# A change to a kernel

A Trainium2 kernel in raw Bass. Each change is traced through the code before it is run; then its result is given, and at the end why.

## The inputs

From the reference program:

~~~python
kernel_name = 'mk_gnn_preln_d2_gnn_r8_21e7b8'
~~~

The reference program's inputs, by name, type and shape:

~~~text
x: float32 [12500, 256]
src: int32 [200000]
dst: int32 [200000]
edge_weight: float32 [200000]
edge_weight1: float32 [200000, 1]
L0_gnn_weight: float32 [256, 256]
L1_gnn_Wq: float32 [256, 256]
L1_gnn_bq: float32 [256]
L1_gnn_Wk: float32 [256, 256]
L1_gnn_bk: float32 [256]
L1_gnn_Wv: float32 [256, 256]
L1_gnn_bv: float32 [256]
L1_gnn_Wo: float32 [256, 256]
L1_gnn_bo: float32 [256]
~~~

## The kernel

This version passes the check below. Parts that the changes do not touch are left out, as marked.

~~~python
from contextlib import ExitStack
import numpy as np
import concourse.bass as bass
from concourse import mybir
P = 128
N = 12500
E = 200000
D = 256
NH = 8
NB = 98
NLAST = N - (NB - 1) * P
T = 1563
J = T + NB - 1
# ... lines 14 to 25 stand in the diff
AX = mybir.AxisListType
class Engine:
    def __init__(self, sem):
        self.sem = sem
        self.count = 0
        self.todo = []
        self.seen = {}
    def waits(self, tokens):
        for t in tokens:
            if t is None:
                continue
            sem, value = t
            if self.seen.get(id(sem), 0) < value:
                self.seen[id(sem)] = value
                self.todo.append(lambda e, sem=sem, value=value: e.wait_ge(sem, value))
    def op(self, fn, *tokens):
        self.waits(tokens)
        self.count += 1
        sem = self.sem
        self.todo.append(lambda e: fn(e).then_inc(sem, 1))
        return (sem, self.count)
    def do(self, fn, *tokens):
        self.waits(tokens)
        self.todo.append(fn)
class Slot:
# ... lines 51 to 53 left out
    def dma(self, eng, fn, *tokens):
        eng.waits(tokens)
        self.count += 16
        sem = self.sem
        eng.todo.append(lambda e: fn(e).then_inc(sem, 16))
# ... lines 59 to 62 left out
def build(nc, x, src, dst, edge_weight, weight, Wq, bq, Wk, bk, Wv, bv, Wo, bo, out, dump=None):
    def dram(name, shape, dt=F32):
        return nc.dram_tensor(name, shape, dt, kind="Internal").ap()
    fields = dram("fields", (JP, 5 * P))
    starts = dram("starts", (JP, P))
    dvec = dram("dvec", (8, JP))
    ivec = dram("ivec", (8, JP), I32)
# ... lines 70 to 75 left out
    kvt = dram("kvt", (NB * P, KVW))
    qt = dram("qt", (NB * P, D))
    x1t = dram("x1t", (NB * P, D))
    with ExitStack() as top:
        top.enter_context(nc.allow_non_contiguous_dma(reason="vectors of one element per partition"))
        def mksem(name):
            return top.enter_context(nc.semaphore(name))
        def sb(stack, name, shape, dt=F32):
            return stack.enter_context(nc.sbuf_tensor(name, shape, dt))
        psum = [top.enter_context(nc.psum_tensor(f"ps{i}", [P, 512], F32)) for i in range(8)]
# ... lines 86 to 95 left out
        def phase(name, program, slots, kept=always):
            with ExitStack() as stack:
                eng = {k: Engine(mksem(f"{name}_{k}")) for k in ("pe", "dve", "act", "pool", "sp")}
                slot = {}
                used = [0, 0]
                for k, n in slots.items():
                    q = k in by_pool
                    while len(kept[q]) < used[q] + n:
                        kept[q].append(Slot(mksem(f"{name}_dma{int(q)}_{len(kept[q])}")))
                    slot[k] = kept[q][used[q]:used[q] + n]
                    used[q] += n
                program(stack, eng, slot)
                block = stack.enter_context(nc.Block())
                for key, deco in (("pe", block.tensor), ("dve", block.vector), ("act", block.scalar),
                                  ("pool", block.gpsimd), ("sp", block.sync)):
                    def run(e, todo=eng[key].todo):
                        for fn in todo:
                            fn(e)
                    deco(run)
        def four(kept, e, name):
            if "regs" not in kept:
                kept["regs"] = [e.alloc_register(f"{name}{i}") for i in range(4)]
            return kept["regs"]
        def bcast(ap, n):
            return ap.rearrange("p (a b) -> p a b", a=1).to_broadcast([P, n, ap.shape[-1]])
# ... lines 121 to 127 left out
        def histogram(stack, en, keyT, ready, name, more=None):
            pe, dve = en["pe"], en["dve"]
            hot = sb(stack, f"hot{name}", [P, 3, W, P], BF16)
            C = sb(stack, f"C{name}", [P, JP])
# ... lines 132 to 148 left out
            scan = None
            for k in range(4):
                n = min(512, T - 512 * k)
                first = scan is None
                scan = dve.op(lambda e, k=k, n=n, first=first: e.tensor_tensor_scan(
# ... lines 154 to 169 left out
        def ranks(stack, en, keyT, ready, name):
            dve = en["dve"]
            C, _, _, t_C = histogram(stack, en, keyT, ready, name)
# ... lines 173 to 180 left out
            def one(t):
# ... lines 182 to 184 left out
            def two(t):
# ... lines 186 to 226 left out
        def start(stack, en, sl):
# ... lines 228 to 232 left out
            ds = sb(stack, "ds", [P, 1])
# ... lines 234 to 236 left out
            t1 = dve.op(lambda e: e.tensor_scalar(ident[:, :], inti[:, :], 0.0, None, ALU.is_equal), a)
# ... lines 238 to 258 left out
            sp.waits([c.token for c in sl["cp"]])
        phase("start", start, {"cp": 3, "ld": 3})
        def sort_pass(k):
            def program(stack, en, sl):
# ... lines 263 to 300 left out
                done = [s.token for s in sl["sc"]]
# ... lines 302 to 313 left out
                sp.waits(done)
# ... lines 315 to 318 left out
        def prep(stack, en, sl):
# ... lines 320 to 380 left out
            for q in (pe, dve, act, pool, sp):
                q.waits([dt, t_fields, prev[0], prev[1]])
            first.close()
            crow = sb(stack, "crow", [P, 13, P])
            def stats():
# ... lines 386 to 391 left out
                for b in range(NB):
                    act.op(lambda e, b=b: e.activation(h[:, b, :], h[:, b, :], ACT.Relu, bias=sc[:, 2, b:b + 1],
                                                       scale=sc[:, 1, b:b + 1]), (dve.sem, dve.count))
# ... lines 395 to 405 left out
            sp.waits([dt, gen.token])
# ... lines 407 to 414 left out
        def l0a(stack, en, sl):
# ... lines 416 to 418 left out
            NT = 20
# ... lines 420 to 426 left out
            with ExitStack() as pre:
                tidx = sb(pre, "tidx", [P, 13], I32)
                bbc = sb(pre, "bbc", [P, JP])
                dl = sb(pre, "dl0", [P, JP])
                si = sb(pre, "si", [P, JP], I32)
                fg = sb(pre, "fg", [P, 2, 5 * P])
# ... lines 433 to 436 left out
                fgfree = [None] * 2
                psfree = [None] * 4
# ... lines 439 to 462 left out
                b4 = dve.op(lambda e: e.tensor_copy(si[:, :], sT[:, :]), psfree[2])
                b4 = dve.op(lambda e: e.tensor_scalar(si[:, :], si[:, :], 7, None, ALU.logical_shift_right), b4)
                b5 = dve.op(lambda e: e.tensor_copy(sdig[:, :], si[:, :]), b4)
            for q in (pe, dve, act, pool, sp):
                q.waits([b3, b5, *psfree, *fgfree, g])
            Ob = sb(stack, "Ob0", [P, 2, W, P], BF16)
            Os = sb(stack, "Os0", [P, 2, W, P], BF16)
            OT = sb(stack, "OT0", [P, NT, P])
# ... lines 471 to 482 left out
            tb = gen.dma(sp, lambda e: e.dma_start(basebc[:, :], bvec.to_broadcast([P, P])), g)
# ... lines 484 to 492 left out
            obtok, ostok, otok, hetok, hedone, rktok, scaled, ranked = ({} for _ in range(8))
# ... lines 494 to 497 left out
            def onehots(w):
                n = min(W, J - w * W)
                j0 = w * W
                obtok[w] = dve.op(lambda e: e.tensor_tensor(
                    Ob[:, w % 2, 0:n, :], bcast(iotab[:, :], n), rows_of(dloc[:, j0:j0 + n]), ALU.is_equal),
                    otok.get((j0 - W) // 4 - 1))
                ostok[w] = dve.op(lambda e: e.tensor_tensor(
                    Os[:, w % 2, 0:n, :], bcast(iotab[:, :], n), rows_of(sdig[:, j0:j0 + n]), ALU.is_equal),
                    ranked.get(j0 - W - 1))
            def columns(j):
                if j >= J:
                    return
                psb = psum[0][:, :].bitcast(BF16)
                w = j // W
                for i in range(4):
                    t = pe.op(lambda e, i=i: e.transpose(psb[:, i * P:(i + 1) * P], Ob[:, w % 2, j % W + i, :],
                                                         identb[:, :]), obtok[w], bank[0])
                bank[0] = otok[j // 4] = act.op(lambda e: e.copy(
                    OT[:, j % NT:j % NT + 4, :], psb[:, 0:4 * P].rearrange("p (j n) -> p j n", n=P)), t,
                    hedone.get(j - NT + 3))
            def products(j):
                if j % 4 == 0:
                    m = min(4, J - j)
                    def ld(e):
                        r = four(vals, e, "l0a")
                        e.load(r[:m], brow[0:1, j:j + m])
                        vals["v"] = [e.snap(x, min_val=0, max_val=NB - 1) for x in r[:m]]
# ... lines 525 to 532 left out
            def weigh(j):
                k = 1 + j % 3
                scaled[j] = bank[k] = act.op(lambda e: e.activation(mt[:, j % NM, 0:D], psum[k][:, 0:D], ACT.Copy,
                                                                    scale=wT[:, j:j + 1]),
# ... lines 537 to 541 left out
                if j % W == W - 1 or j == J - 1:
                    w = j // W
                    n = j % W + 1
                    j0 = w * W
# ... lines 546 to 565 left out
            pool.waits(mfree)
            sp.waits([dt, t_z])
        phase("l0a", l0a, {"gen": 1, "gen2": 1, "fg": 2, "cg": 2, "ms": 3 * W})
        hstack.close()
        def l0b(stack, en, sl):
            pe, dve, act, pool, sp = (en[k] for k in ("pe", "dve", "act", "pool", "sp"))
            (gen,) = sl["gen"]
            acc = sb(stack, "acc0", [P, NB, D])
# ... lines 574 to 590 left out
            O = sb(part, "O1", [P, 2, W, P])
# ... lines 592 to 611 left out
            ofree = [None] * 2
            vs, vd = {}, {}
            mtok, otok, ptok = {}, {}, {}
            S = {"acc": None}
            sp.waits([g])
            dve.waits([az, k])
            def load(w):
                for j in range(w * W, min(J, (w + 1) * W)):
                    if j % 4 == 0:
                        n = min(4, J - j)
                        def lds(e, j=j, n=n):
                            r = four(vs, e, "l0s")
                            e.load(r[:n], rows[0:1, 0, j:j + n])
                            vs["v"] = [e.snap(x, min_val=0, max_val=T - 1) for x in r[:n]]
                        sp.do(lds)
                    mtok[j] = sl["m"][j % NM].dma(sp, lambda e, j=j: e.dma_start(
                        mt[:, j % NM, :], msgs[bass.ds(vs["v"][j % 4] * P, P), :]), mfree[j % NM])
            def onehots(w):
                if w >= NW:
                    return
                j0 = w * W
                n = min(W, J - j0)
                s0 = j0 % NM
                a = dve.op(lambda e: e.tensor_tensor(sl8[:, w % 2, 0:n], mt[:, s0:s0 + n, D], bbc[:, j0:j0 + n],
                                                     ALU.subtract), *[mtok[j] for j in range(j0, j0 + n)])
                otok[w] = dve.op(lambda e: e.tensor_tensor(
                    O[:, w % 2, 0:n, :], bcast(iota[:, :], n), rows_of(sl8[:, w % 2, 0:n]), ALU.is_equal),
                    a, ofree[w % 2])
# ... lines 640 to 646 left out
            def add(j):
                if j % 4 == 0:
                    n = min(4, J - j)
                    def ld(e):
                        r = four(vd, e, "l0d")
                        e.load(r[:n], rows[0:1, 1, j:j + n])
                        vd["v"] = [e.snap(x, min_val=0, max_val=NB - 1) for x in r[:n]]
                    dve.do(ld)
                def fn(e):
                    t = acc[:, bass.ds(vd["v"][j % 4], 1), :].rearrange("p a b -> p (a b)")
                    return e.tensor_tensor(t, t, psum[j % 4][:, 0:D], ALU.add)
                S["acc"] = bank[j % 4] = dve.op(fn, ptok.pop(j), S["acc"])
# ... lines 659 to 669 left out
            for q in (pe, dve, act, pool, sp):
                q.waits([last, t_w, bt, *t_wt, *mfree])
# ... lines 672 to 687 left out
            def x_product(b):
                for f in range(2):
                    m[b] = pe.op(lambda e, f=f: e.matmul(psum[b % 4][:, 0:D], lhsT=acc[:, b, f * P:(f + 1) * P],
                                                         rhs=wts[:, f, :], start=(f == 0), stop=(f == 1)), bank[b % 4])
            def x_add(b):
                a[b] = bank[b % 4] = xfree[b % NX] = dve.op(lambda e: e.tensor_tensor(
                    acc[:, b, :], xt[:, b % NX, :], psum[b % 4][:, 0:D], ALU.add), m[b], l[b])
            def x_stats(b):
                sfree[b % 4] = dve.op(lambda e: e.bn_stats(stt[:, b % 4, :], acc[:, b, :]), a[b], sfree[b % 4])
                sl["st"][b % 4].dma(sp, lambda e: e.dma_start(x1t[b * P:(b + 1) * P, :], acc[:, b, :]), a[b],
# ... lines 698 to 700 left out
            pipeline([x_load, lambda b: None, lambda b: None, x_product, x_add, x_stats, x_aggr], NB)
            nrm = norm_all(dve, act, mv, sc, epst, *sfree, t_eps)
            NY = 3
# ... lines 704 to 706 left out
            kvo = sb(stack, "kvo", [P, NY, KVW])
# ... lines 708 to 712 left out
            ofree = [None] * NY
            def h_norm(b):
                s = b % NY
                hd[b] = act.op(lambda e: e.activation(ht[:, s, :], acc[:, b, :], ACT.Relu, bias=sc[:, 2, b:b + 1],
                                                      scale=sc[:, 1, b:b + 1]), nrm, hfree[s])
            def h_turn(b):
# ... lines 719 to 724 left out
                cp[b] = bank[k] = act.op(lambda e: e.copy(hT[:, b % NY, :], psum[k][:, 0:D]), tr[b], hTfree[b % NY])
# ... lines 726 to 737 left out
            def h_out(b):
                s = b % NY
                k, k2 = 2 + b % 2, 4 + b % 3
                a1 = bank[k] = dve.op(lambda e: e.tensor_tensor(qo[:, s, :], psum[k][:, 0:D], bias[:, 0, :], ALU.add),
                                      qm[b], ofree[s])
                dve.op(lambda e: e.tensor_tensor(kvo[:, s, 0:D], psum[k2][:, 0:D], bias[:, 1, :], ALU.add),
                       km[b], t_one)
                a3 = bank[k2] = dve.op(lambda e: e.tensor_tensor(
                    kvo[:, s, D:KVW].rearrange("p (h d) -> p h d", h=NH)[:, :, 0:32],
                    psum[k2][:, D:2 * D].rearrange("p (h d) -> p h d", h=NH),
                    bias[:, 2, :].rearrange("p (h d) -> p h d", h=NH), ALU.add))
                o = sl["qo"][s]
                o.dma(sp, lambda e: e.dma_start(qt[b * P:(b + 1) * P, :], qo[:, s, :]), a1)
                ofree[s] = o.dma(sp, lambda e: e.dma_start(kvt[b * P:(b + 1) * P, :], kvo[:, s, :]), a3)
            pipeline([h_norm, h_turn, h_products, h_out], NB)
            sp.waits(ofree + [q.token for q in sl["st"]])
        phase("l0b", l0b, {"gen": 1, "m": 3 * W, "w": 3, "x": 6, "st": 4, "qo": 3})
        def l1(stack, en, sl):
            pe, dve, act, pool, sp = (en[k] for k in ("pe", "dve", "act", "pool", "sp"))
            (gen,) = sl["gen"]
            acc = sb(stack, "acc2", [P, NB, NH, 33])
# ... lines 759 to 771 stand in the diff
                tidx = sb(pre, "tidx2", [P, 13], I32)
                same = sb(pre, "same", [P, JP + 1])
                tmp = sb(pre, "tmpI", [P, JP], I32)
                dl = sb(pre, "dl", [P, JP])
                fg = sb(pre, "fg2", [P, 2, 5 * P])
                g = gen.dma(sp, lambda e: e.dma_start(tidx[:, :], ivec[0:1, :].rearrange("a (c p) -> p (a c)", p=P)))
                g = gen.dma(sp, lambda e: e.dma_start(same[:, 1:JP + 1], dvec[3:4, :].to_broadcast([P, JP])))
                fgfree = [None] * 2
                psfree = [None] * 2
                for c in range(13):
                    s = c % 2
                    lf = sl["fg"][s].dma(pool, lambda e, c=c, s=s: e.indirect_dma_start(
                        fg[:, s, :], None, fields, bass.IndirectOffsetOnAxis(ap=tidx[:, c:c + 1], axis=0)),
                        g, fgfree[s])
                    for i, (dstt, k) in enumerate(((dl, 1), (sI, 0), (FT, 3), (LT, 4))):
                        a = pe.op(lambda e, i=i, s=s, k=k: e.transpose(psum[i % 2][:, 0:P],
                                                                       fg[:, s, k * P:(k + 1) * P], ident[:, :]),
                                  lf, psfree[i % 2])
# ... lines 790 to 798 stand in the diff
                    fgfree[s] = a
                a = dve.op(lambda e: e.scalar_tensor_tensor(
                    out=dloc[:, :], in0=same[:, 1:JP + 1], scalar=-float(P), in1=dl[:, :], op0=ALU.mult,
                    op1=ALU.add), psfree[0], psfree[1], g)
                m = dve.op(lambda e: e.memset(same[:, 0:1], -1.0), g)
                t = dve.op(lambda e: e.tensor_copy(tmp[:, :], same[:, 1:JP + 1]), g)
                r0 = dve.op(lambda e: e.tensor_copy(irow[0:1, :], tmp[0:1, :]), t)
# ... lines 806 to 822 stand in the diff
            PM = sb(stack, "PM", [64, P])
            PL = sb(stack, "PL", [P, W, 9])
            absent = sb(stack, "absent", [P, W])
            val = sb(stack, "val", [P, NH, W])
            D0 = sb(stack, "D0", [P, 2, NH, W])
# ... lines 828 to 837 stand in the diff
            dve.waits([az])
            kvfree = [None] * NK
            ofree = [None] * NOF
# ... lines 841 to 848 stand in the diff
            S = {"carry": t_carry, "d0": t_d0}
            def onehots(w):
                n = min(W, J - w * W)
                j0 = w * W
                obtok[w] = dve.op(lambda e: e.tensor_tensor(
                    Ob[:, w % 2, 0:n, :], bcast(iotab[:, :], n),
                    dloc[:, j0:j0 + n].rearrange("p (j a) -> p j a", a=1).to_broadcast([P, n, P]), ALU.is_equal),
                    obfree[w % 2])
            def columns(j):
                if j >= J:
                    return
                psb = psum[0][:, :].bitcast(BF16)
                w = j // W
                for i in range(4):
                    t = pe.op(lambda e, i=i: e.transpose(psb[:, i * P:(i + 1) * P], Ob[:, w % 2, j % W + i, :],
                                                         identb[:, :]), obtok[w], S.get("otp"))
                S["otp"] = otok[j // 4] = act.op(lambda e: e.copy(
                    OT[:, j % NT:j % NT + 4, :], psb[:, 0:4 * P].rearrange("p (j n) -> p j n", n=P)), t,
                    metok.get((j - NT) // W))
            def gather(j):
                if j < J:
                    kvtok[j] = sl["kv"][j % NK].dma(pool, lambda e: e.indirect_dma_start(
                        kv[:, j % NK, :], None, kvt, bass.IndirectOffsetOnAxis(ap=sI[:, j:j + 1], axis=0)),
                        kvfree[j % NK])
            def queries(j):
                if j >= J:
                    return
                if j % 4 == 0:
                    m = min(4, J - j)
                    def lds(e):
                        r = four(vs, e, "l1s")
                        e.load(r[:m], irow[0:1, j:j + m])
                        vs["b"] = [e.snap(x, min_val=0, max_val=NB - 1) for x in r[:m]]
                        r = four(vs.setdefault("B", {}), e, "l1t")
                        e.load(r[:m], irow[32:33, j:j + m])
                        vs["s"] = [e.snap(x, min_val=0, max_val=NQ - 1) for x in r[:m]]
                        r = four(vs.setdefault("C", {}), e, "l1u")
                        e.load(r[:m], irow[64:65, j:j + m])
                        vs["n"] = [e.snap(x, min_val=0, max_val=1) for x in r[:m]]
                    sp.do(lds)
                qtok[j] = sl["q"][j % NQ].dma(sp, lambda e: e.dma_start(
# ... lines 890 to 943 stand in the diff
                        act.waits([ofree[(j0 + i) % NOF]])
                        oftok[j0 + i] = None
                    o = act.op(lambda e, k=k, m=m: e.copy(Of[:, (j0 + k) % NOF:(j0 + k) % NOF + m, :],
                                                          Ob[:, w % 2, k:k + m, :]), obtok[w])
# ... lines 948 to 976 stand in the diff
                    ab = dve.op(lambda e: e.memset(val[:, :, :], 0.0), ab)
                yield
                v = dve.op(lambda e: e.tensor_tensor(
                    val[:, :, 0:n], v9[:, 0:n, 0:NH].rearrange("p j h -> p h j"), bcast(absent[:, 0:n], NH),
                    ALU.add), ab, S.get("scan"))
# ... lines 982 to 989 stand in the diff
                    val[:, :, :].rearrange("p a b -> p (a b)"), 0.0, ALU.add, ALU.max), v, d1)
                yield
                r = S["scan"] = dve.op(lambda e: e.tensor_tensor_scan(
                    ref[:, :, :].rearrange("p a b -> p (a b)")[:, ::-1],
# ... lines 994 to 1006 stand in the diff
                S["carry"] = dve.op(lambda e: e.tensor_copy(carry[:, :], ref[:, :, n - 1]), al)
# ... lines 1008 to 1086 stand in the diff
            wot = kv[:, 1:2, 0:2 * D].rearrange("p a (b d) -> p (a b) d", b=2)
            bias = kv[:, 2, 0:D]
            l = w[0].dma(sp, lambda e: e.dma_start(wraw, Wo.rearrange("(a p) d -> p a d", p=P)), *kvfree)
            bt = w[1].dma(sp, lambda e: e.dma_start(
                bias, bo.rearrange("(a d) -> a d", a=1).to_broadcast([P, D])))
            c = None
            for a in range(2):
                for b in range(2):
                    t = pe.op(lambda e, a=a, b=b: e.transpose(psum[0][:, 0:P], wraw[:, a, b * P:(b + 1) * P],
                                                              ident[:, :]), l, c, S["otp"])
                    c = act.op(lambda e, a=a, b=b: e.copy(wot[:, b, a * P:(a + 1) * P], psum[0][:, 0:P]), t,
                               *kvfree)
            t_wo = c
            rs = sI[:, 0:NB * NH].bitcast(F32).rearrange("p (b h) -> p b h", h=NH)
            a = dve.op(lambda e: e.tensor_scalar(rs, acc[:, :, :, 32], 1e-30, None, ALU.max), S_acc)
            t_rs = dve.op(lambda e: e.reciprocal(rs, rs), a)
# ... lines 1103 to 1109 stand in the diff
            ot = lambda b: kv[:, 3 + b % 3, 0:D]
            oT = lambda b: kv[:, 6 + b % 3, 0:D]
            xt = lambda b: kv[:, 9 + b % 6, 0:D]
            def o_load(b):
                l[b] = sl["x"][b % 6].dma(sp, lambda e: e.dma_start(xt(b), x1t[b * P:(b + 1) * P, :]), xf[b % 6])
            def o_scale(b):
                a[b] = dve.op(lambda e: e.tensor_tensor(
                    ot(b).rearrange("p (h d) -> p h d", h=NH), acc[:, b, :, 0:32],
                    rs[:, b, :].rearrange("p (h a) -> p h a", a=1).to_broadcast([P, NH, 32]), ALU.mult),
                    t_rs, otfr[b % 3])
            def o_turn(b):
# ... lines 1121 to 1124 left out
                c[b] = bank[k] = act.op(lambda e: e.copy(oT(b), psum[k][:, 0:D]), t[b], oTfr[b % 3])
            def o_product(b):
                k = UB[b % 3]
                for f in range(2):
                    m[b] = oTfr[b % 3] = pe.op(lambda e, f=f: e.matmul(
                        psum[k][:, 0:D], lhsT=oT(b)[:, f * P:(f + 1) * P], rhs=wot[:, f, :], start=(f == 0),
                        stop=(f == 1)), c[b], t_wo, bank[k])
                a2[b] = dve.op(lambda e: e.tensor_tensor(xt(b), xt(b), bias, ALU.add), l[b], bt)
            def o_out(b):
                k = UB[b % 3]
                n = P if b < NB - 1 else NLAST
                z = bank[k] = dve.op(lambda e: e.tensor_tensor(xt(b), xt(b), psum[k][:, 0:D], ALU.add), a2[b], m[b])
# ... lines 1137 to 1143 stand in the diff
    import numpy as _np
    import concourse.bacc as _bacc
    from concourse import mybir as _mybir
    from concourse.bass_utils import run_bass_kernel_spmd as _run
    nc = _bacc.Bacc("TRN2", target_bir_lowering=False, num_devices=1)
    arrays, args = {}, []
    for name in _INS:
        a = _np.ascontiguousarray(inputs[name])
        arrays[f"in_{name}"] = a
# ... lines 1153 to 1157 left out
~~~

## The check

Each version is built for the chip and then run in the instruction-level simulator with its race detector on. The run must end, and the outputs must be finite and agree with the reference within bounds. A version can fail by a data race, a semaphore race, a deadlock, NaN or inf, wrong values, a read of memory that it has not written, or a refusal by the build. The simulator fills memory that was never written with NaN and refuses most reads of bytes that still belong to an earlier tile.

## Change 1, to the kernel above

~~~diff
--- before.py
+++ after.py
@@ -14,12 +14,15 @@
 JP = 13 * P
 W = 8
 NW = -(-J // W)
+NQ2 = J // 2
+PERIOD = "XPAXPAXPAAXAXPOXAXAXPAXPXBPBBPBBB"
 KVW = 256 + NH * 33
 ROW = 257
 BIG = 1.0e30
 SCALE = float(np.float32(1.0) / np.sqrt(np.float32(32.0)))
 F32 = mybir.dt.float32
 I32 = mybir.dt.int32
+U8 = mybir.dt.uint8
 BF16 = mybir.dt.bfloat16
 ALU = mybir.AluOpType
 ACT = mybir.ActivationFunctionType
@@ -759,13 +762,13 @@
             irow = sb(stack, "irow", [P, JP], I32)
             sI = sb(stack, "sI", [P, JP], I32)
             dloc = sb(stack, "dloc2", [P, JP], BF16)
-            FT = sb(stack, "FT", [P, JP], BF16)
-            LT = sb(stack, "LT", [P, JP], BF16)
-            link = sb(stack, "link", [P, JP], BF16)
-            link0 = sb(stack, "link0", [P, NW])
-            NK = 20
+            FT = sb(stack, "FT", [P, JP], U8)
+            LT = sb(stack, "LT", [P, JP], U8)
+            link = sb(stack, "link", [P, JP], U8)
+            NK = 22
+            AHEAD = 6
             NQ = 4
-            NOF = 12
+            NOF = 16
             NT = 20
             az = pool.op(lambda e: e.memset(acc[:, :, :, :], 0.0))
             with ExitStack() as pre:
@@ -790,9 +793,6 @@
                         if k == 0:
                             psfree[i % 2] = dve.op(lambda e, i=i, c=c, dstt=dstt: e.tensor_scalar(
                                 dstt[:, c * P:(c + 1) * P], psum[i % 2][:, 0:P], float(N - 1), None, ALU.min), a)
-                        elif k == 3:
-                            psfree[i % 2] = act.op(lambda e, i=i, c=c, dstt=dstt: e.activation(
-                                dstt[:, c * P:(c + 1) * P], psum[i % 2][:, 0:P], ACT.Copy, scale=-BIG), a)
                         else:
                             psfree[i % 2] = act.op(lambda e, i=i, c=c, dstt=dstt: e.copy(
                                 dstt[:, c * P:(c + 1) * P], psum[i % 2][:, 0:P]), a)
@@ -806,17 +806,15 @@
                 r1 = dve.op(lambda e: e.tensor_scalar(irow[32:33, :], tmp[32:33, :], NQ - 1, None, ALU.bitwise_and), t)
                 a = dve.op(lambda e: e.tensor_tensor(dl[:, :], same[:, 1:JP + 1], same[:, 0:JP], ALU.not_equal), a, m)
                 r2 = dve.op(lambda e: e.tensor_copy(irow[64:65, :], dl[64:65, :]), a)
-                t1 = dve.op(lambda e: e.tensor_scalar(link[:, :], dl[:, :], -BIG, None, ALU.mult), a)
-                t_pre = dve.op(lambda e: e.tensor_scalar(
-                    link0[:, :], dl[:, :].rearrange("p (w i) -> p w i", i=W)[:, 0:NW, 0], -BIG, None, ALU.mult), a)
+                t1 = dve.op(lambda e: e.tensor_copy(link[:, :], dl[:, :]), a)
             for q in (pe, dve, act, pool, sp):
-                q.waits([r0, r1, r2, t1, t_pre, psfree[0], psfree[1], fgfree[0], fgfree[1]])
+                q.waits([r0, r1, r2, t1, psfree[0], psfree[1], fgfree[0], fgfree[1]])
             kv = sb(stack, "kv", [P, NK, KVW], F32)
             qb = sb(stack, "qb", [P, NQ, D])
             Ob = sb(stack, "Ob", [P, 2, W, P], BF16)
             Of = sb(stack, "Of", [P, NOF, P])
             OT = sb(stack, "OT2", [P, NT, P])
-            prod = sb(stack, "prod", [P, 2, D])
+            prod = sb(stack, "prod", [P, 2, 2, D])
             sims = sb(stack, "sims", [P, 2, NH, W])
             FB = sb(stack, "FB", [P, NH, W])
             FS = sb(stack, "FS", [64, P])
@@ -828,10 +826,11 @@
             fw = sb(stack, "fw", [P, NH, W])
             ref = sb(stack, "ref", [P, NH, W])
             carry = sb(stack, "carry", [P, NH])
+            cut = sb(stack, "cut", [P, 1])
             alpha = sb(stack, "alpha", [P, 2, NH])
             dd = sb(stack, "dd", [P, NH, W])
             pp = sb(stack, "pp", [P, 2, NH, W])
-            pv = sb(stack, "pv", [P, 2, NH * 33])
+            pv = sb(stack, "pv", [P, 4, NH * 33])
             t_carry = dve.op(lambda e: e.memset(carry[:, :], -BIG))
             t_d0 = act.op(lambda e: e.activation(D0[:, :, :, :].rearrange("p a b c -> p (a b c)"), iota[:, :],
                                                  ACT.Copy, scale=0.0, bias=-BIG))
@@ -841,8 +840,9 @@
             obfree = [None] * 2
             obtok, metok = {}, {}
             prodfree = [None] * 2
-            qefree = [None] * 3
-            ufree = [None] * 2
+            qefree = [None] * 2
+            ufree = [None] * 4
+            ufull = [None] * 4
             qdone = {}
             kvtok, qtok, otok, qetok, simtok, simfree, oftok = {}, {}, {}, {}, {}, {}, {}
             vs, vp, vd = {}, {}, {}
@@ -890,54 +890,60 @@
                     qb[:, bass.ds(vs["s"][j % 4], 1), :].rearrange("p a d -> p (a d)"),
                     qt[bass.ds(vs["b"][j % 4] * P, P), :], cond=vs["n"][j % 4],
                     bounds_check="skip_entire_dma"), qdone.get(j - NQ))
-            def expand(j):
-                if j >= J:
+            def expand(q):
+                if q >= NQ2:
                     return
-                if j % 4 == 0:
-                    m = min(4, J - j)
+                if q % 2 == 0:
                     def ldp(e):
                         r = four(vp, e, "l1p")
-                        e.load(r[:m], irow[32:33, j:j + m])
-                        vp["s"] = [e.snap(x, min_val=0, max_val=NQ - 1) for x in r[:m]]
+                        e.load(r[:4], irow[32:33, 2 * q:2 * q + 4])
+                        vp["s"] = [e.snap(x, min_val=0, max_val=NQ - 1) for x in r[:4]]
                     pe.do(ldp)
-                qetok[j] = qdone[j] = pe.op(lambda e: e.matmul(
-                    psum[1 + j % 3][:, 0:D], lhsT=OT[:, j % NT, :],
-                    rhs=qb[:, bass.ds(vp["s"][j % 4], 1), :].rearrange("p a d -> p (a d)"), start=True, stop=True),
-                    otok[j // 4], qtok[j], qefree[j % 3])
+                for j in (2 * q, 2 * q + 1):
+                    qetok[q] = qdone[j] = pe.op(lambda e, j=j: e.matmul(
+                        psum[1 + q % 2][:, j % 2 * D:j % 2 * D + D], lhsT=OT[:, j % NT, :],
+                        rhs=qb[:, bass.ds(vp["s"][j % 4], 1), :].rearrange("p a d -> p (a d)"), start=True,
+                        stop=True), otok[j // 4], qtok[j], qefree[q % 2])
             def scores(w):
                 n = min(W, J - w * W)
-                for i in range(n):
-                    j = w * W + i
-                    gather(j + 4)
-                    queries(j + 3)
-                    if i == 2 and w + 1 < NW:
-                        onehots(w + 1)
-                        columns(j + 6)
-                    if i == 5:
-                        columns(j + 7)
-                    expand(j + 2)
-                    pr = dve.op(lambda e, j=j: e.tensor_tensor(
-                        prod[:, j % 2, :], psum[1 + j % 3][:, 0:D],
-                        kv[:, j % NK, 0:D], ALU.mult), qetok.pop(j), kvtok[j], prodfree[j % 2])
-                    qefree[j % 3] = pr
+                for c in range(n // 2):
+                    q = w * W // 2 + c
+                    j = 2 * q
+                    for k in range(j + AHEAD, j + AHEAD + 2):
+                        gather(k)
+                    if c == 2 and w + 1 < NW:
+                        columns(w * W + W)
+                    if c == 3:
+                        columns(w * W + W + 4)
+                    expand(q + 1)
+                    queries(j + 6)
+                    queries(j + 7)
+                    s = j % NK
+                    pr = qefree[q % 2] = dve.op(lambda e, q=q, s=s: e.tensor_tensor(
+                        prod[:, q % 2, :, :], psum[1 + q % 2][:, :].rearrange("p (a d) -> p a d", a=2),
+                        kv[:, s:s + 2, 0:D], ALU.mult), qetok.pop(q), kvtok[j], kvtok[j + 1], prodfree[q % 2])
                     yield
-                    r = prodfree[j % 2] = dve.op(lambda e, j=j, w=w, i=i: e.tensor_reduce(
-                        sims[:, w % 2, :, i], prod[:, j % 2, :].rearrange("p (h d) -> p h d", h=NH), AX.X,
+                    r = prodfree[q % 2] = dve.op(lambda e, q=q, c=c: e.tensor_reduce(
+                        sims[:, w % 2, :, 2 * c:2 * c + 2].rearrange("p h i -> p i h"),
+                        prod[:, q % 2, :, :].rearrange("p a (h d) -> p a h d", h=NH), AX.X,
                         ALU.add), pr, simfree.get(w - 2))
-                    if n < W and i == n - 1:
-                        r = dve.op(lambda e, w=w, n=n: e.memset(sims[:, w % 2, :, n:W], 0.0), r)
+                    if n < W and c == n // 2 - 1:
+                        r = dve.op(lambda e: e.memset(sims[:, w % 2, :, n:W], 0.0), r)
                     simtok[w] = r
                     yield
             def softmax(w):
                 n = min(W, J - w * W)
                 j0 = w * W
-                fb = act.op(lambda e: e.copy(FB[:, :, :], bcast(FT[:, j0:j0 + W], NH)), S.get("tf"))
-                d1 = act.op(lambda e: e.copy(D0[:, 0, :, 1:W], bcast(link[:, j0 + 1:j0 + W], NH)), S.get("scan"),
-                            S["d0"])
-                d2 = act.op(lambda e: e.copy(D0[:, 1, :, 0:W - 1], bcast(link[:, j0 + 1:j0 + W], NH)))
-                tf = S["tf"] = pe.op(lambda e: e.transpose(psum[4][0:64, P:2 * P],
+                fb = act.op(lambda e: e.activation(FB[:, :, :], bcast(FT[:, j0:j0 + W], NH), ACT.Copy,
+                                                     scale=-BIG), S.get("tf"))
+                d1 = act.op(lambda e: e.activation(D0[:, 0, :, 1:W], bcast(link[:, j0 + 1:j0 + W], NH), ACT.Copy,
+                                                     scale=-BIG), S.get("scan"), S["d0"])
+                d2 = act.op(lambda e: e.activation(D0[:, 1, :, 0:W - 1], bcast(link[:, j0 + 1:j0 + W], NH),
+                                                     ACT.Copy, scale=-BIG))
+                d3 = act.op(lambda e: e.activation(cut[:, :], link[:, j0:j0 + 1], ACT.Copy, scale=-BIG), S.get("al"))
+                tf = S["tf"] = pe.op(lambda e: e.transpose(psum[3][0:64, P:2 * P],
                                                            FB[:, :, :].rearrange("p a b -> p (a b)"), ident[:, :]),
-                                     fb, S.get("b4"))
+                                     fb, S.get("d"))
                 for k in range(0, n, 4):
                     m = min(4, n - k)
                     for i in range(k, k + m):
@@ -948,29 +954,28 @@
                     for i in range(k, k + m):
                         oftok[j0 + i] = o
                 obfree[w % 2] = o
-                ts = pe.op(lambda e: e.transpose(psum[4][0:64, 0:P],
+                ts = pe.op(lambda e: e.transpose(psum[3][0:64, 0:P],
                                                  sims[:, w % 2, :, :].rearrange("p a b -> p (a b)"), ident[:, :]),
                            simtok[w])
-                fs = act.op(lambda e: e.copy(FS[:, :], psum[4][0:64, P:2 * P]), tf, ts, S.get("pm"))
+                fs = act.op(lambda e: e.copy(FS[:, :], psum[3][0:64, P:2 * P]), tf, ts, S.get("pm"))
                 yield
-                pm = S["pm"] = dve.op(lambda e: e.tensor_tensor_scan(PM[:, :], FS[:, :], psum[4][0:64, 0:P], 0.0,
+                pm = S["pm"] = dve.op(lambda e: e.tensor_tensor_scan(PM[:, :], FS[:, :], psum[3][0:64, 0:P], 0.0,
                                                                      ALU.add, ALU.max), fs, ts, S.get("tb"))
-                tb = S["tb"] = pe.op(lambda e: e.transpose(psum[4][:, 2 * P:2 * P + 64], PM[:, :],
+                tb = S["tb"] = pe.op(lambda e: e.transpose(psum[3][:, 2 * P:2 * P + 64], PM[:, :],
                                                            ident[0:64, 0:64]), pm)
                 l2 = act.op(lambda e: e.copy(PL[:, :, NH], LT[:, j0:j0 + W]), S.get("m9"))
                 yield
-                pl = S["b4"] = dve.op(lambda e: e.tensor_tensor(
+                pl = dve.op(lambda e: e.tensor_tensor(
                     PL[:, :, 0:NH].rearrange("p j h -> p h j"),
-                    psum[4][:, 2 * P:2 * P + 64].rearrange("p (h j) -> p h j", h=NH),
+                    psum[3][:, 2 * P:2 * P + 64].rearrange("p (h j) -> p h j", h=NH),
                     bcast(LT[:, j0:j0 + W], NH), ALU.mult), tb, S.get("m9"))
                 for i in range(n):
-                    m9 = pe.op(lambda e, i=i: e.matmul(psum[5][:, i * 9:(i + 1) * 9], lhsT=Of[:, (j0 + i) % NOF, :],
+                    m9 = pe.op(lambda e, i=i: e.matmul(psum[3][:, 320 + i * 9:320 + (i + 1) * 9], lhsT=Of[:, (j0 + i) % NOF, :],
                                                        rhs=PL[:, i, :], start=True, stop=True),
                                pl, l2, oftok[j0 + i], S.get("d"))
                 S["m9"] = m9
                 yield
-                yield
-                v9 = psum[5][:, 0:W * 9].rearrange("p (j k) -> p j k", k=9)
+                v9 = psum[3][:, 320:320 + W * 9].rearrange("p (j k) -> p j k", k=9)
                 ab = dve.op(lambda e: e.tensor_scalar(absent[:, 0:n], v9[:, 0:n, NH], BIG, -BIG, ALU.mult, ALU.add),
                             m9)
                 if n < W:
@@ -982,8 +987,8 @@
                 S["val"] = v
                 yield
                 v = dve.op(lambda e: e.scalar_tensor_tensor(
-                    out=val[:, :, 0], in0=carry[:, :], scalar=link0[:, w:w + 1], in1=val[:, :, 0], op0=ALU.add,
-                    op1=ALU.max), v, S["carry"])
+                    out=val[:, :, 0], in0=carry[:, :], scalar=cut[:, :], in1=val[:, :, 0], op0=ALU.add,
+                    op1=ALU.max), v, S["carry"], d3)
                 yield
                 f = dve.op(lambda e: e.tensor_tensor_scan(
                     fw[:, :, :].rearrange("p a b -> p (a b)"), D0[:, 0, :, :].rearrange("p a b -> p (a b)"),
@@ -994,13 +999,13 @@
                     D0[:, 1, :, :].rearrange("p a b -> p (a b)")[:, ::-1],
                     fw[:, :, :].rearrange("p a b -> p (a b)")[:, ::-1], 0.0, ALU.add, ALU.max), f, d2, S.get("me"))
                 for i in range(n):
-                    me = pe.op(lambda e, i=i: e.matmul(psum[5][:, 128 + i * NH:128 + (i + 1) * NH],
+                    me = pe.op(lambda e, i=i: e.matmul(psum[3][:, 392 + i * NH:392 + (i + 1) * NH],
                                                        lhsT=OT[:, (j0 + i) % NT, :], rhs=ref[:, :, i], start=True,
                                                        stop=True), r, S.get("d"))
                 metok[w] = S["me"] = me
                 yield
-                al = dve.op(lambda e: e.scalar_tensor_tensor(
-                    out=alpha[:, 0, :], in0=carry[:, :], scalar=link0[:, w:w + 1], in1=ref[:, :, 0], op0=ALU.add,
+                al = S["al"] = dve.op(lambda e: e.scalar_tensor_tensor(
+                    out=alpha[:, 0, :], in0=carry[:, :], scalar=cut[:, :], in1=ref[:, :, 0], op0=ALU.add,
                     op1=ALU.subtract), r, S.get("ex"))
                 ex = S["ex"] = act.op(lambda e: e.activation(alpha[:, 1, :], alpha[:, 0, :], ACT.Exp, scale=SCALE),
                                       al, S.get("resc"))
@@ -1008,79 +1013,107 @@
                 yield
                 d = S["d"] = simfree[w] = dve.op(lambda e: e.tensor_tensor(
                     dd[:, :, 0:n], sims[:, w % 2, :, 0:n],
-                    psum[5][:, 128:128 + n * NH].rearrange("p (j h) -> p h j", h=NH), ALU.subtract), me,
+                    psum[3][:, 392:392 + n * NH].rearrange("p (j h) -> p h j", h=NH), ALU.subtract), me,
                     S.get("pp"))
                 S["pp"] = act.op(lambda e: e.activation(pp[:, w % 2, :, 0:n], dd[:, :, 0:n], ACT.Exp, scale=SCALE),
-                                 d, S.get(f"ppf{w % 2}"))
-                yield
-                def rescale(e):
-                    r = four(vd, e, "l1d")
-                    e.load(r[:1], irow[0:1, j0:j0 + 1])
-                    b = e.snap(r[0], min_val=0, max_val=NB - 1)
-                    t = acc[:, bass.ds(b, 1), :, :].rearrange("p a h d -> p (a h) d")
-                    return e.tensor_tensor(t, t, alpha[:, 1, :].rearrange("p (h a) -> p h a", a=1)
-                                           .to_broadcast([P, NH, 33]), ALU.mult)
-                S["acc"] = S["resc"] = dve.op(rescale, ex, S.get("acc"))
+                                 d, S.get(f"ppf{w % 2}"), S.get(f"ppd{w % 2}"))
                 yield
             def sums(w):
                 n = min(W, J - w * W)
                 utok = {}
-                def weigh(i):
+                def load(i):
+                    def ld(e):
+                        r = four(vd, e, "l1d")
+                        e.load(r[:4], irow[0:1, w * W + i:w * W + i + 4])
+                        vd["v"] = [e.snap(x, min_val=0, max_val=NB - 1) for x in r[:4]]
+                    dve.do(ld)
+                def rescale(e):
+                    t = acc[:, bass.ds(vd["v"][0], 1), :, :].rearrange("p a h d -> p (a h) d")
+                    return e.tensor_tensor(t, t, alpha[:, 1, :].rearrange("p (h a) -> p h a", a=1)
+                                           .to_broadcast([P, NH, 33]), ALU.mult)
+                def weigh(c):
+                    i = 2 * c
                     j = w * W + i
-                    p = kvfree[j % NK] = dve.op(lambda e: e.tensor_tensor(
-                        pv[:, j % 2, :].rearrange("p (h d) -> p h d", h=NH),
-                        kv[:, j % NK, D:KVW].rearrange("p (h d) -> p h d", h=NH),
-                        pp[:, w % 2, :, i:i + 1].to_broadcast([P, NH, 33]), ALU.mult),
-                        S["pp"], S.get(f"pv{j % 2}"), kvtok.pop(j))
-                    utok[i] = S[f"pv{j % 2}"] = ofree[j % NOF] = pe.op(lambda e: e.matmul(
-                        psum[6 + j % 2][:, 0:NH * 33], lhsT=Of[:, j % NOF, :], rhs=pv[:, j % 2, :], start=True,
-                        stop=True), p, ufree[j % 2])
-                    S[f"ppf{w % 2}"] = p
+                    if c % 2 == 0:
+                        for k in range(2):
+                            p = kvfree[(j + k) % NK] = pool.op(lambda e, k=k: e.tensor_tensor(
+                                pv[:, (j + k) % 4, :].rearrange("p (h d) -> p h d", h=NH),
+                                kv[:, (j + k) % NK, D:KVW].rearrange("p (h d) -> p h d", h=NH),
+                                pp[:, w % 2, :, i + k:i + k + 1].to_broadcast([P, NH, 33]), ALU.mult),
+                                S["pp"], ufull[(j + k) % 4], kvtok.pop(j + k))
+                            sumup(i + k, p)
+                        S[f"ppf{w % 2}"] = p
+                    else:
+                        p = kvfree[j % NK] = kvfree[(j + 1) % NK] = dve.op(lambda e: e.tensor_tensor(
+                            pv[:, j % 4:j % 4 + 2, :].rearrange("p a (h d) -> p a h d", h=NH),
+                            kv[:, j % NK:j % NK + 2, D:KVW].rearrange("p a (h d) -> p a h d", h=NH),
+                            pp[:, w % 2, :, i:i + 2].rearrange("p h (a b) -> p a h b", b=1)
+                            .to_broadcast([P, 2, NH, 33]), ALU.mult),
+                            S["pp"], ufull[j % 4], ufull[(j + 1) % 4], kvtok.pop(j), kvtok.pop(j + 1))
+                        for k in range(2):
+                            sumup(i + k, p)
+                        S[f"ppd{w % 2}"] = p
+                def sumup(i, p):
+                    j = w * W + i
+                    utok[i] = ufull[j % 4] = ofree[j % NOF] = pe.op(lambda e: e.matmul(
+                        psum[4 + j % 4][:, 0:NH * 33], lhsT=Of[:, j % NOF, :], rhs=pv[:, j % 4, :], start=True,
+                        stop=True), p, ufree[j % 4])
                 def add(i):
                     j = w * W + i
-                    if i % 4 == 0:
-                        m = min(4, n - i)
-                        def ld(e):
-                            r = four(vd, e, "l1d")
-                            e.load(r[:m], irow[0:1, j:j + m])
-                            vd["v"] = [e.snap(x, min_val=0, max_val=NB - 1) for x in r[:m]]
-                        dve.do(ld)
+                    if i == 4:
+                        load(4)
                     def fn(e):
                         t = acc[:, bass.ds(vd["v"][i % 4], 1), :, :].rearrange("p a h d -> p (a h d)")
-                        return e.tensor_tensor(t, t, psum[6 + j % 2][:, 0:NH * 33], ALU.add)
-                    S["acc"] = ufree[j % 2] = dve.op(fn, utok.pop(i), S["acc"])
+                        return e.tensor_tensor(t, t, psum[4 + j % 4][:, 0:NH * 33], ALU.add)
+                    S["acc"] = ufree[j % 4] = dve.op(fn, utok.pop(i), S["acc"])
+                load(0)
+                S["acc"] = S["resc"] = dve.op(rescale, S["ex"], S.get("acc"))
                 weigh(0)
                 yield
-                for i in range(1, n):
-                    weigh(i)
+                weigh(1)
+                yield
+                for i in (0, 1):
+                    add(i)
                     yield
-                    add(i - 1)
+                if n > 4:
+                    weigh(2)
                     yield
-                add(n - 1)
-                yield
+                for i in (2, 3):
+                    add(i)
+                    yield
+                if n > 4:
+                    weigh(3)
+                    yield
+                    for i in range(4, n):
+                        add(i)
+                        yield
+            for j in range(AHEAD):
+                gather(j)
             for j in range(4):
-                gather(j)
-            for j in range(3):
                 queries(j)
             onehots(0)
             columns(0)
             columns(4)
             expand(0)
-            expand(1)
-            for w in range(NW + 1):
-                one = scores(w) if w < NW else iter(())
-                two = softmax(w - 1) if w >= 1 else iter(())
-                three = sums(w - 1) if w >= 1 else iter(())
-                turns = 0
-                live = True
-                while live:
-                    live = next(one, 1) is None
-                    if next(two, 1) is None:
-                        live = True
+            queries(4)
+            queries(5)
+            done = iter(())
+            later = done
+            for w in range(NW + 2):
+                steps = {"P": scores(w) if w < NW else done, "X": softmax(w - 1) if 1 <= w <= NW else done,
+                         "A": later, "B": sums(w - 1) if 1 <= w <= NW else done}
+                for k in PERIOD:
+                    if k == "O":
+                        if w + 1 < NW:
+                            onehots(w + 1)
                     else:
-                        for _ in range(4):
-                            live = (next(three, 1) is None) or live
-                    turns += 1
+                        next(steps[k], None)
+                for k in "XP":
+                    assert next(steps[k], 1) == 1
+                for _ in steps["A"]:
+                    pass
+                later = steps["B"]
+            assert next(later, 1) == 1
             S_acc = S["acc"]
             w = sl["w"]
             wraw = kv[:, 0:1, 0:2 * D].rearrange("p a (b d) -> p (a b) d", b=2)
@@ -1103,7 +1136,7 @@
             for q in (dve, act, sp):
                 q.waits(kvfree)
             UB = (3, 6, 7)
-            pe.waits([*qefree, *ufree])
+            pe.waits([*qefree, *ufree, S["d"]])
             bank = {k: None for k in range(1, 8)}
             otfr, oTfr, xf = [None] * 3, [None] * 3, [None] * 6
             l, a, t, c, m, a2 = ({} for _ in range(6))
@@ -1137,7 +1170,7 @@
                 xf[b % 6] = sl["o"][b % 6].dma(sp, lambda e: e.dma_start(out[b * P:b * P + n, :], xt(b)[0:n, :]), z)
             pipeline([o_load, lambda b: None, o_scale, o_turn, o_product, o_out], NB)
             sp.waits(xf)
-        phase("l1", l1, {"gen": 1, "fg": 2, "kv": 20, "q": 4, "w": 2, "x": 6, "o": 6})
+        phase("l1", l1, {"gen": 1, "fg": 2, "kv": 22, "q": 4, "w": 2, "x": 6, "o": 6})
 _INS = ["x", "src", "dst", "edge_weight", "L0_gnn_weight", "L1_gnn_Wq", "L1_gnn_bq", "L1_gnn_Wk", "L1_gnn_bk",
         "L1_gnn_Wv", "L1_gnn_bv", "L1_gnn_Wo", "L1_gnn_bo"]
 def kernel(**inputs):
~~~

### Trace

1. Hunks in order.
 - Constants: NQ2 = J // 2, PERIOD and U8 appear.
 - FT, LT and link become uint8, link0 goes, NK is 20→22, NOF is 12→16, and AHEAD = 6.
 - FT is now a plain copy, and link is a copy of dl.
 - prod doubles, pv goes from 2 to 4 slots, and cut [P,1] is added.
 - qefree has 2 entries, ufree 4, ufull 4.
 - expand and scores work on column pairs in banks 1 and 2.
 - softmax moves from banks 4 and 5 into bank 3 and loses one yield.
 - sums puts half the products on Pool, uses banks 4..7, and takes over the rescale.
 - The driver follows PERIOD. The epilogue waits on S["d"], and the kv semaphores become 22.

2. Sizes. J = 1563+97 = 1660, NW = 208, the last window has n = 4, JP = 1664, NQ2 = 830. PERIOD holds 8 P, 10 X, 8 A, 6 B and one O at position 15. scores yields 4·2 = 8. The printed yields of softmax number 10. sums yields 12 (6 when n = 4). The asserts `next(steps[k], 1) == 1` for X and P therefore hold, including w = 207 (P has 4 yields) and w = 208. B takes the first 6 steps of sums (through add(2)). A takes the rest in 7 calls, ending by position 22, before B starts at 26. The two sums generators never interleave, so vd and utok are not mixed.

3. Can a cycle of waits arise? Each wait uses a token returned by an already emitted op, and each queue follows emission order. Every wait points backward, so no cycle forms. The danger is a token fetched too early, which would be a race. The next steps test those.

4. kv slots. Step c of window w gathers 8w+2c+6 and +7 after `kvfree[j % NK]`. Their old owners are 8w+2c-16 and -15, which are window w-2, items 2c and 2c+1. At c = 0, 1, 2 these are weigh(0), (1), (2), emitted in B of iteration w-1. At c = 3 it is weigh(3), the second A call at position 6, while that gather is in P#7 at position 27. All are present. The K half is read by DVE `pr`. weigh waits S["pp"], which follows `d` on DVE after all scores, so the gather is ordered after that read too. Pairs `kv[:, s:s+2, 0:D]` start at even s ≤ 20, so no pair wraps.

5. Queries. The prologue issues 0..3, expand(0), then 4 and 5, which wait qdone[0] and qdone[1]. At q = 0, expand(1) sets qdone[2] and [3] before queries(6) and (7) need them. A middle q repeats this: queries(2q+6) needs qdone[2q+2] from expand(q+1). Each q semaphore is incremented again only after PE consumed its earlier value. The last load, q = 828, reads irow columns 1656..1659.

6. Bank 1+q%2 receives two matmuls at columns 0 and 256, each start=True. Does the second destroy the first? The Trainium skill's PSUM page says `first_mm` clears bits, not data, and nothing accumulates afterwards. Data stays. expand(q+1) waits qefree from pr(q-1), so the DVE read and the PE write are ordered.

7. Ob and OT. onehots(w+1) at position 15 waits obfree set at X#1, and columns(8w+8) in P#5 (position 21) finds obtok. For columns(8w+12) the needed token is metok[w-1]. It is set in X#8 (position 20), and the columns call is at 27. columns(8w+8) needs metok[w-2], set one iteration earlier. expand(4w+4) is emitted after columns(8w+8) within or before the same c = 3 step. OT is safe.

8. Of has 16 slots, so window w reuses those of w-2, whose sums are fully emitted in the iteration before. `act.waits([ofree[...]])` therefore carries the right tokens.

9. Bank 3. Regions are 0..127 for ts, 128..255 for tf, 256..319 for tb, 320..391 for m9 and 392..455 for me. They are disjoint, but a bank conflict concerns the whole bank. Chain: tf waits the previous d; fs waits tf and ts; pm waits fs; tb waits pm; pl waits tb; m9 waits pl; ab waits m9; me waits r, which follows v on DVE; d waits me. No PE write is concurrent with an ACT or DVE access. Dropping b4 loses nothing, since d comes after pl.

10. cut. Written by ACT d3 after S["al"], the last reader of the previous window. `v` waits d3, and al comes after v on DVE. link at column 0 is 1 because same[:, 0] is -1, so it matches the old link0. FT, LT and dl act as flags; the lines that produce field 3 are left out, but its use as a reset scaled by -BIG fits 0/1. With 0/1 a uint8 store is exact, and -BIG is applied in fp32 afterwards.

11. sums. Slots 0,1 of pv belong to Pool and 2,3 to DVE, since W is 8. weigh(2) needs ufull of items 0,1 and its matmuls need ufree from add(0), add(1); both are emitted. weigh(3) follows add(2), add(3). Weights pp[w%2] are rewritten only after ppf (Pool) and ppd (DVE). rescale waits S["ex"], and the next ex waits resc, emitted an iteration earlier. load(0) precedes rescale, and load(4) precedes add(4).

12. Operand legality. Pool reads kv and pp and writes pv, all SBUF, so the no-PSUM rule is met. Partitions align, hence each Q7 core uses its own. The DVE product has three free dimensions [2,8,33] with a zero-step last one. The reduce maps [2,8,32] to [2,8]. These shapes agree.

13. Space. Large l1 tensors: acc 103488, irow and sI 13312, dloc 3328, three flags 4992, kv 45760, qb 4096, Ob 4096, Of 8192, OT 10240, prod 4096, pv 4224. That is 205824, and the small ones add about 4260, near 210084 of about 212,800. Top-level constants are partly left out, so the total cannot be closed. Growth is 10368+4 minus 5824, about 4.5 KiB. This is the remaining doubt.

14. Epilogue. Engines wait kvfree, PE waits every ufree, qefree and S["d"], so banks 1..7 are free; bank 0 uses S["otp"]. The kv views stop at slot 14.

15. No fault was found. The riskiest new access is bank 3 shared by five PE products and their readers, closed by `fb, S.get("d")` and the chain in step 9. The forecast is a pass, with a build refusal over space as the main alternative.

Verdict before the run: it passes the check (chance of passing: 84 in 100).

### Result

The version passed the check.

## Why change 1 passed

A near version read memory that it had not written, or went out of bounds:

~~~text
RuntimeError: Attempt to read data for sbuf tensor kv (id: 131) accessed memory that's potentially conflicting with
  - tmpI (line 87, 
~~~

From that version to this one:

~~~diff
--- before.py
+++ after.py
@@ -920,9 +920,9 @@
                     queries(j + 7)
                     s = j % NK
-                    pr = qefree[q % 2] = dve.op(lambda e: e.tensor_tensor(
+                    pr = qefree[q % 2] = dve.op(lambda e, q=q, s=s: e.tensor_tensor(
                         prod[:, q % 2, :, :], psum[1 + q % 2][:, :].rearrange("p (a d) -> p a d", a=2),
                         kv[:, s:s + 2, 0:D], ALU.mult), qetok.pop(q), kvtok[j], kvtok[j + 1], prodfree[q % 2])
                     yield
-                    r = prodfree[q % 2] = dve.op(lambda e: e.tensor_reduce(
+                    r = prodfree[q % 2] = dve.op(lambda e, q=q, c=c: e.tensor_reduce(
                         sims[:, w % 2, :, 2 * c:2 * c + 2].rearrange("p h i -> p i h"),
                         prod[:, q % 2, :, :].rearrange("p a (h d) -> p a h d", h=NH), AX.X,
~~~

The place most easily broken is the pair loop in `scores`. `op` stores each function in `todo`, and `run` calls it only after the whole program has been traced. A lambda there that takes a loop variable from outside sees the last trip's value. The passing line fixes the indices when the op is recorded: `dve.op(lambda e, q=q, s=s: e.tensor_tensor(`. The reduce likewise has `q=q, c=c`.

The near version lacks exactly these defaults. In window 0 the last trip is c = 3, giving q = 3 and s = 6. Its first product would thus read `kv[:, 6:8, 0:D]` and bank 2, while its waits, evaluated at recording, cover `kvtok[0]`, `kvtok[1]` and `qetok` for q = 0. Gathers 6 and 7 are issued in that step, but nothing makes this product wait for them.

The message names a read of `kv` that conflicts with `tmpI`, a tile of the closed `pre` stack. That fits slots not yet overwritten; slots 6 and 7 in the first product are likely, as the message gives no instruction.

In the passing version slots 0:2 are read after their own two gathers. `w` and `n` may stay unbound because each `scores(w)` call has its own. The rule comes from the code (deferred calls), and the message shows its effect.

On a chip. No chip run of this version is shown, and a pass in the simulator leaves that open.

The trace in hindsight. The forecast was right. Steps 4 and 9 carried most of it: gather tokens present before slot reuse, and the bank 3 chain. One detail of step 1 is false: it says `softmax` loses one yield, but the diff removes two, the second of the pair after `S["m9"] = m9` and the one between `S["pp"]` and the moved rescale, so it goes from 12 to the 10 that step 2 counts. The forecast does not depend on it. Recounting gives 8 P, 10 X, 8 A, 6 B, one O at 15; growth of 10372 less 5824, or 4548 bytes; and 205824 + 4260 = 210084.

The gap is an omission. Step 3 treats a token fetched too early as the danger, and no step asks which `q`, `s` and `c` the stored lambdas see when called. Step 4 takes `kv[:, s:s + 2, 0:D]` at the right slot without that test.

The result settles step 13's open space total, and for the checked inputs step 10's reading of field 3 as a 0/1 flag, which rested on left-out lines.

To carry over. When a change wraps recorded ops in a new loop inside a generator, check that every loop variable used in a stored lambda is bound as a default, since the wait tokens are evaluated at recording but the operand indices only when the lambda is called.
